# A change to a kernel

A Trainium2 kernel in raw Bass. Each change is traced through the code before it is run; then its result is given, and at the end why.

## The inputs

From the reference program:

~~~python
kernel_name = 'mk_perceiver_d1_seqx_r2_9a9650'
~~~

The reference program's inputs, by name, type and shape:

~~~text
x: float32 [16, 64, 512]
ctx_768: float32 [16, 1601, 384]
L0_xattn_ln1_g: float32 [512]
L0_xattn_ln1_b: float32 [512]
L0_xattn_ln2_g: float32 [384]
L0_xattn_ln2_b: float32 [384]
L0_xattn_Wq: float32 [512, 512]
L0_xattn_bq: float32 [512]
L0_xattn_Wk: float32 [384, 512]
L0_xattn_bk: float32 [512]
L0_xattn_Wv: float32 [384, 512]
L0_xattn_bv: float32 [512]
L0_xattn_Wo: float32 [512, 512]
L0_xattn_bo: float32 [512]
L0_attn_Wq: float32 [512, 512]
L0_attn_bq: float32 [512]
L0_attn_Wk: float32 [512, 512]
L0_attn_bk: float32 [512]
L0_attn_Wv: float32 [512, 512]
L0_attn_bv: float32 [512]
L0_attn_Wo: float32 [512, 512]
L0_attn_bo: float32 [512]
L0_attn_rel_emb: float32 [1023, 32]
L0_ffn_W1: float32 [2048, 512]
L0_ffn_b1: float32 [2048]
L0_ffn_W2: float32 [512, 2048]
L0_ffn_b2: float32 [512]
~~~

## The kernel

This version passes the check below. Parts that the changes do not touch are left out, as marked.

~~~python
from contextlib import ExitStack
import concourse.bass as bass
from concourse import mybir
F32 = mybir.dt.float32
F16 = mybir.dt.float16
BF16 = mybir.dt.bfloat16
ALU = mybir.AluOpType
ACT = mybir.ActivationFunctionType
AX = mybir.AxisListType
P = 128
def build_program(nc, A, out):
    B, L, D = A["x"].shape
    _, S, DC = A["ctx_768"].shape
    E = A["L0_xattn_Wq"].shape[1]
    ROWS = B * L
    NT = ROWS // P
    KD, KC, KE = D // P, DC // P, E // P
    FT = S // P
    TAIL = S - FT * P
    NJ = FT + 1
    NP = B // 2
    CH = 4
    NCH = (NJ + CH - 1) // CH
    NL = (NJ + 1) // 2
    LEAD = 6
    STATS_AT = [0, 2, 2, 2, 2, 2, 3]
    NB = (NJ + 1) // 2
    NK = FT * P + TAIL
    WARM = 20
    LF = 3
    SMALL_AT = 6
    SCALE = float(E) ** -0.5
    EPS = 1e-5
    ctx = ExitStack()
    with ctx:
        def sb(name, shape, dt=F32):
            return ctx.enter_context(nc.sbuf_tensor(name, shape, dt))
        def sem(name):
            return ctx.enter_context(nc.semaphore(name))
        bank = [ctx.enter_context(nc.psum_tensor(f"bank{i}", [P, 512], F32)) for i in range(2)]
        s_ps = ctx.enter_context(nc.psum_tensor("s_ps", [P, 2048], F32))
        scores_ps = [s_ps[:, 0:1024], s_ps[:, 1024:2048]]
        u_ps = ctx.enter_context(nc.psum_tensor("u_ps", [P, 512], F32))
        max_ps = ctx.enter_context(nc.psum_tensor("max_ps", [P, 512], F32))
        ones_f = sb("ones_f", [P, P])
        ident_f = sb("ident_f", [P, P])
        ident_h = sb("ident_h", [P, P], F16)
        minus_half = sb("minus_half", [P, 16])
        x_sb = sb("x_sb", [P, NT, D])
        VEC = {}
        rows = 0
        for key, n in (("xattn_ln1_g", KD), ("xattn_ln1_b", KD), ("xattn_bq", KE), ("xattn_bk", KE),
                       ("xattn_ln2_g", KC), ("xattn_ln2_b", KC), ("xattn_bv", KE), ("attn_bq", KD),
                       ("attn_bk", KD), ("ffn_b1", A["L0_ffn_b1"].shape[0] // P)):
            VEC[key] = (rows, n)
            rows += n
        NVEC = rows
        vec = sb("vec", [P, NVEC])
        vec_s = sb("vec_s", [P, NVEC])
        def cols(key, c):
            return vec_s[:, VEC[key][0] + c:VEC[key][0] + c + 1]
        def col(key, c):
            return vec[:, VEC[key][0] + c:VEC[key][0] + c + 1]
        yT_all = sb("yT_all", [P, KD, ROWS])
        cT = yT_all[:, 0:KC, :]
        u_const = sb("u_const", [P, KC])
        c_const = sb("c_const", [P, 1])
        cq = sb("cq", [P, NT])
        sv_vec = sb("sv_vec", [P, KE])
        AREA = 174 * 1024 - 64
        area = sb("area", [P, AREA // 4])
        def carve(at, shape, dt=F32):
            size = 1
            for n in shape[1:]:
                size *= n
            size *= mybir.dt.size(dt)
            assert at % 4 == 0 and at + size <= AREA, (at, size)
            v = area[0:shape[0], at // 4:(at + size + 3) // 4]
            v = v if dt == F32 else v.bitcast(dt)
            if len(shape) > 2:
                letters = "abcde"[:len(shape) - 1]
                v = v.rearrange(f"p ({' '.join(letters)}) -> p {' '.join(letters)}", **{l: n for l, n in zip(letters[1:], shape[2:])})
            return v, at + (size + 3) // 4 * 4
        at = 0
        wq, at = carve(at, [P, KD, E])
        wk, at = carve(at, [P, KC, E])
        wqT, at = carve(at, [P, KE, D])
        wkT, at = carve(at, [P, KE, DC + 1])
        wqk, at = carve(at, [P, KD, DC + 1])
        xwo, _ = carve(0, [P, KE, D])
        xwv, _ = carve(KD * E * 4, [P, KC, E])
        wvT, _ = carve((KD + KC) * E * 4, [P, KE, DC])
        DENSE_KEPT = at
        vec_rows, _ = carve(at, [NVEC, P])
        xwvo, at = carve(at, [P, KC, D])
        ln_st, ln_at = carve(at, [P, NT, 6])
        ln_mv, ln_at = carve(ln_at, [P, NT, 2])
        ln_ve, ln_at = carve(ln_at, [P, NT])
        ln_r, ln_at = carve(ln_at, [P, NT])
        abv, _ = carve(at, [P, D])
        xvo_bias, at = carve(at, [P, D])
        F = A["L0_ffn_b1"].shape[0]
        KF = F // P
        H = D // A["L0_attn_rel_emb"].shape[1]
        DH = D // H
        HC = P // DH
        HP = H // 2
        REL = 2 * L
        MAXP = (A["L0_attn_rel_emb"].shape[0] + 1) // 2
        rows16, _ = carve(at, [P, 5, H])
        rel_rows, at = carve(at, [REL, HC, DH])
        relT, at = carve(at, [P, REL])
        anti_f, at = carve(at, [P, P])
        xbo, at = carve(at, [P, D])
        abo, at = carve(at, [P, D])
        fb2, at = carve(at, [P, D])
        small, at = carve(at, [P, 80])
        DENSE_BIG = at
        WPIECE = 4 * F // 4
        wsum_raw, _ = carve(0, [P, 4, WPIECE])
        def pair(shape, dt=F32):
            nonlocal at
            v0, at = carve(at, shape, dt)
            v1, at = carve(at, shape, dt)
            return [v0, v1]
        a_sb, at = carve(at, [P, KC, ROWS])
        raw = pair([P, 2, NJ, DC])
        y, free = carve(at - 2 * NJ * DC * 4, [P, NT, D])
        padded, free = carve(free, [P, KC + KD + KE, 32])
        part_rows, free = carve(free, [P, 3, 512])
        assert free <= at
        xT = pair([P, 2, KC, CH * P])
        yw, _ = carve(at - 2 * KC * CH * P * 4, [P, D])
        pb, at = carve(at, [P, NK])
        NS = 2 * NJ
        st = pair([P, NS, 6])
        mv = pair([P, NS, 2])
        ve = pair([P, NS])
        rs = pair([P, NS])
        negmu = pair([P, NS])
        mx, at = carve(at, [P, NCH])
        mone, at = carve(at, [P, 1])
        mq, at = carve(at, [P, 1])
        ebias, at = carve(at, [P, 1])
        zs, at = carve(at, [P, 3])
        zt, at = carve(at, [P, 1])
        rz, at = carve(at, [P, 2])
        pT = yT_all[:, KC, :].rearrange("p (s k) -> p s k", k=P)
        NSLOT = ROWS // P
        at = 0
        awq, at = carve(at, [P, KD, D])
        awk, at = carve(at, [P, KD, D])
        awv, at = carve(at, [P, KD, D])
        awo, at = carve(at, [P, KD, D])
        cnat, at = carve(at, [P, DC])
        assert at <= DENSE_KEPT
        at = DENSE_BIG
        w1T, at = carve(at, [P, KD, F], F16)
        w2T, at = carve(at, [P, KF, D], F16)
        ln2_mv, at = carve(at, [P, NT, 2])
        ln2_r, at = carve(at, [P, NT])
        yn, at = carve(at, [P, D])
        yT, at = carve(at, [P, KD, P])
        q2T, at = carve(at, [P, KD, P])
        k2T, at = carve(at, [P, KD, P])
        v2, at = carve(at, [P, 2, D // 2])
        gs, at = carve(at, [P, H, REL])
        rsk, at = carve(at, [P, H, L])
        early_wraw = [carve(at + i * WPIECE * 4, [P, WPIECE])[0] for i in range(2)]
        ssb, at = carve(at, [P, H, L])
        psb, at = carve(at, [P, H, L])
        ptT, at = carve(at, [P, HP, P])
        ctxT, at = carve(at, [P, KD, P])
        zn, at = carve(at, [P, D])
        zh, at = carve(at, [P, KD, P], F16)
        zl, at = carve(at, [P, KD, P], F16)
        wneg, _ = carve(at, [P, WPIECE], F16)
        wter = [carve(at + (i + 1) * WPIECE * 2, [P, WPIECE], F16)[0] for i in range(3)]
        gf, at = carve(at, [P, KF, P])
        gh, at = carve(at, [P, KF, P], F16)
        gl, at = carve(at, [P, KF, P], F16)
        xb2, at = carve(at, [P, D])
        ot, at = carve(at, [P, D])
        xc, at = carve(at, [P, D])
        wraw = [None, None]
        for i in range(2):
            wraw[i], at = carve(at, [P, WPIECE])
        wraw += early_wraw
        def sm(a, n=1):
            return small[:, a:a + n]
        STAT1, MV1, VE1, RS1, STAT2, MV2, VE2, RS2 = 0, 6, 8, 9, 10, 16, 18, 19
        WSUM, WSCALE, WTHR, WNTHR, BMAX, FS, FINV, BEXP = 56, 28, 30, 32, 39, 40, 41, 42
        ksc = sm(48, KD)
        skew = nc.dram_tensor("skew", (P, H * REL), F32, kind="Internal").ap()
        ws, wr, ww = bank[0], bank[1], max_ps
        hbank = [s_ps[:, 512 * i:512 * (i + 1)] for i in range(HC)]
        gbank = [scores_ps[1][:, 0:512], scores_ps[1][:, 512:1024]]
        names = []
        names += ("consts_ready ident_ready padding_set vec_loaded vec_turned vec_ready wq_loaded "
                    "wk_loaded xvo_loaded").split()
        names += ("ln_stat ln_aggr ln_var ln_rstd ln_done xT_ready yT_out").split()
        names += ("query_weights_ps query_weights_out crow_ps cq_products cq_sums cq_ready folded_ps a_ready xvo_ps "
                    "xvo_taken padding_zeroed vectors_padded part_rows_ps part_rows_out").split()
        names += ("key_stats_done key_moments_done negmu_ready var_ready rstd_ready key_normed key_normed_v key_turned "
                    "turned_copied").split()
        names += ("chunk_scored chunk_max pair_max max_shifted exp_bias_ready exp_done sums_added reciprocal_ready "
                    "pt_turned pt_taken tile_weighted context_scaled").split()
        names += ("dense_loaded rows_loaded abv_loaded zeros_done anti_ready small_ps b1_step b1_max_step "
                    "small_step small_done wsum_done wthr_ready neg_done ternary_done turned_w_ps turned_w_taken "
                    "x_biased").split()
        names += ("xattn_ps xattn_taken residual_ready ln1_stats ln1_moments ln1_var ln1_rstd "
                    "y_ready y_turned yT_taken").split()
        names += ("q_ps q_taken k_ps k_taken v_ps v_taken relative_ps relative_taken skew_stored skew_loaded").split()
        names += ("att_scores_ps clip_done radd_done rowmax_done rowsub_done rowexp_done rowsum_done row_scale_step "
                    "probs_ready probs_turned probs_taken values_ps values_taken att_out_ps att_out_taken ln2_stats "
                    "ln2_moments ln2_var ln2_rstd z_ready residual2_ready").split()
        names += ("z_turned z_high_ready z_low_ready hidden_ps gelu_done gelu_high_ready gelu_low_ready0 "
                    "gelu_low_ready1 ffn_out_ps out_ready stored").split()
        s = {n: sem(n) for n in names}
        raw_loaded = [[sem(f"raw_loaded{b}{k}") for k in range(NL)] for b in range(2)]
        x_loaded = [sem(f"x_loaded{h}") for h in range(2)]
        wsum_loaded = [sem(f"wsum_loaded{i}") for i in range(4)]
        wraw_loaded = [sem(f"wraw_loaded{i}") for i in range(4)]
        ctx_in = A["ctx_768"]
        tb = [s_ps[:, 512 * i:512 * (i + 1)] for i in range(4)]
        xb3 = [bank[0], bank[1], max_ps]
        OUT_S = 3 * KE
        OUT_T = OUT_S + KE
        OUT_C = OUT_T + KD + 2
        XVO_TURNED, XVO_ROW = KE, KE + KC + 1
        WO_OUT = KE
        EXTRA = {j: ("fold", j) for j in range(KC)}
        EXTRA |= {KC + i: ("xvo", i) for i in range(XVO_ROW + 1)}
        PT_USES = [(k, q, g) for k in range(NP + 2) for q, g in ((k - 1, 0), (k - 2, NCH), (k - 1, 1), (k - 1, 2), (k - 1, 3))
                   if 0 <= q < NP]
        PT_COUNT = {(q, g): i for i, (k, q, g) in enumerate(PT_USES)}
        FBANK = [wr, ww, wr, ww]
        TURN_AT = [{"q": [0], "k": [1], "relative": [2, 3], "values": [4, 5], "att_o": [6, 7]},
                   {}, {"scores": [8], "xattn_o": [9], "y_turn": [10], "q": [11],
                             "att_values": [12, 13], "att_o": [14, 15]}]
        W_BUF = [2, 3, 0, 1, 0, 1, 0, 1]
        W_BEFORE = {4: 2, 5: 3, 6: 4, 7: 5}
        NW = 8
        def w_piece(i):
            if i < NW // 2:
                return A["L0_ffn_W1"].rearrange("(c p) e -> p c e", p=P)[:, 4 * i:4 * i + 4, :]
            return A["L0_ffn_W2"].rearrange("(c p) e -> p c e", p=P)[:, i - 4:i - 3, :]
        def at_least(eng, semaphore, value):
            if not (isinstance(value, int) and value <= 0):
                eng.wait_ge(semaphore, value)
        def stat_at(u, j):
            return 4 * (j // 2) + 2 * u + j % 2 if j < FT else 2 * FT + u
        POOL_NORMS = 3 * (NB - 1) + 2
        def tiles_of(b):
            return range(2 * b, min(2 * b + 2, NJ))
        def score_of(ch):
            return s_ps[:, ch * CH * P:(ch + 1) * CH * P] if ch < NCH - 1 else max_ps[:, 0:TAIL]
        tbank = [bank[0], bank[1], s_ps[:, 1536:2048]]
        def wait_alone(eng, semaphore, value):
            eng.wait_ge(s["ident_ready"], 1)
            eng.wait_ge(semaphore, value)
        out_rows = out.rearrange("b l d -> (b l) d")
        def rows(t):
            return slice(t * P, (t + 1) * P) if isinstance(t, int) else bass.ds(t * P, P)
        def tile(t):
            return x_sb[:, t, :] if isinstance(t, int) else x_sb[:, bass.ds(t, 1), :].squeeze(1)
        def run_dense(eng, step):
            for t in range(NT + LF):
                step(t, t < NT, 1 <= t <= NT, t >= LF)
        block = ctx.enter_context(nc.Block())
        @block.sync
        def _(sp):
# ... lines 273 to 278 left out
            def load_pair(p, k):
                b = p % 2
                for u in range(2):
                    if 2 * k < FT:
                        full = ctx_in[2 * p + u, 0:FT * P, :].rearrange("(p j) d -> p j d", j=FT)
                        sp.dma_start(raw[b][:, u, 2 * k:2 * k + 2, :], full[:, 2 * k:2 * k + 2, :]).then_inc(raw_loaded[b][k], 16)
                    else:
                        sp.dma_start(raw[b][0:TAIL, u, FT, :], ctx_in[2 * p + u, FT * P:S, :]).then_inc(raw_loaded[b][k], 16)
            def load_next(p, k):
                sp.wait_ge(s["tile_weighted"], NJ * (p - 2) + min(2 * k + 2, NJ))
                load_pair(p, k)
# ... lines 290 to 298 left out
            def load_for_sum(i):
                if i >= 4:
                    sp.wait_ge(s["wsum_done"], 2 * (i - 3))
                src = w_piece(i)
                sp.dma_start(wsum_raw[:, i % 4, :].rearrange("p (c e) -> p c e", c=src.shape[1]), src).then_inc(wsum_loaded[i % 4], 16)
# ... lines 304 to 321 left out
            def load_w(i):
                if i in W_BEFORE:
                    sp.wait_ge(s["ternary_done"], W_BEFORE[i] + 1)
                src = w_piece(i)
                sp.dma_start(wraw[W_BUF[i]].rearrange("p (c e) -> p c e", c=src.shape[1]), src).then_inc(wraw_loaded[W_BUF[i]], 16)
# ... lines 327 to 333 left out
            def skew_store(t):
                at_least(sp, s["radd_done"], t)
                sp.wait_ge(s["relative_taken"], HC * (t + 1))
                sp.dma_start(skew, gs.rearrange("p h r -> p (h r)")).then_inc(s["skew_stored"], 16)
            def skew_load(t):
                sp.wait_ge(s["skew_stored"], 16 * (t + 1))
                for v in range(2):
                    src = bass.AP(tensor=skew.tensor, offset=v * L * H * REL + L - 1, ap=[[H * REL - 1, L], [REL, H], [1, L]])
                    sp.dma_start(rsk[v * L:(v + 1) * L, :, :], src).then_inc(s["skew_loaded"], 16)
            def store(t):
                wait_alone(sp, s["out_ready"], t + 1)
                sp.dma_start(out_rows[rows(t), :], ot).then_inc(s["stored"], 16)
            def dense(t, proj, att, ffn):
                if proj:
                    skew_store(t)
                    skew_load(t)
                if t < 2:
                    for i in range(4 + 2 * t, 6 + 2 * t):
                        load_w(i)
                if ffn:
                    store(t - LF)
            run_dense(sp, dense)
            sp.wait_ge(s["stored"], 16 * NT)
        @block.gpsimd
        def _(pool):
# ... lines 359 to 368 left out
            def rstd(p, g):
                b, n = p % 2, 4 if g < NB - 1 else 2
                sl = slice(4 * g, 4 * g + n)
                pool.wait_ge(s["var_ready"], NB * p + g + 1)
                pool.tensor_tensor(rs[b][:, sl], ve[b][:, sl], minus_half[:, 0:n], ALU.pow).then_inc(s["rstd_ready"], 1)
                pool.wait_ge(s["negmu_ready"], NB * p + g + 1)
                pool.wait_ge(s["rstd_ready"], NB * p + g + 1)
            def norm(p, j, u):
                b, i, m = p % 2, stat_at(u, j), P if j < FT else TAIL
                pool.tensor_scalar(raw[b][0:m, u, j, :], raw[b][0:m, u, j, :], negmu[b][0:m, i:i + 1], rs[b][0:m, i:i + 1],
                                   ALU.add, ALU.mult).then_inc(s["key_normed"], 1)
            pool.affine_select(out=anti_f[:, :], in_=ones_f[:, :], compare_op=ALU.is_equal, fill=0.0, base=-(P - 1),
                               pattern=[[1, P]], channel_multiplier=1).then_inc(s["anti_ready"], 1)
            def with_bias(p):
                if p == 2:
                    pool.wait_ge(s["rows_loaded"], 16 * (HC + 3))
                    pool.wait_ge(s["xvo_taken"], WO_OUT + XVO_ROW)
                    pool.tensor_tensor(xbo, xbo, xvo_bias, ALU.add).then_inc(s["x_biased"], 1)
                else:
                    pool.wait_ge(s["x_biased"], 1)
                    for t in (2 * (p - 3), 2 * (p - 3) + 1):
                        pool.tensor_tensor(x_sb[:, t, :], x_sb[:, t, :], xbo, ALU.add).then_inc(s["x_biased"], 1)
# ... lines 391 to 399 left out
            def pw(a, b, t, var, done):
                pool.wait_ge(s[var], t + 1)
                pool.tensor_tensor(sm(b), sm(a), minus_half[:, 0:1], ALU.pow).then_inc(s[done], 1)
            pool.wait_ge(s["pt_taken"], len(PT_USES))
            def dense(t, proj, att, ffn):
                if proj:
                    pw(VE1, RS1, t, "ln1_var", "ln1_rstd")
                if att:
                    pool.wait_ge(s["ln2_var"], t)
                    pool.tensor_tensor(ln2_r[:, t - 1:t], sm(VE2), minus_half[:, 0:1], ALU.pow).then_inc(s["ln2_rstd"], 1)
                if ffn:
                    pool.wait_ge(s["att_out_taken"], t - LF + 1)
                    at_least(pool, s["out_ready"], t - LF)
                    pool.tensor_tensor(xb2, tile(t - LF), fb2, ALU.add).then_inc(s["residual2_ready"], 1)
            run_dense(pool, dense)
        @block.scalar
        def _(act):
# ... lines 417 to 424 left out
            def row_parts(i):
                act.wait_ge(s["part_rows_ps"], i + 1)
                src, m, n = ((u_ps, KC * 32, E), (max_ps, P, E), (u_ps, P, DC + 1))[i]
                act.copy(part_rows[0:m, i, 0:n], src[0:m, 0:n]).then_inc(s["part_rows_out"], 1)
# ... lines 429 to 440 left out
            def rows_out(h):
                for t in range(NT // 2 * h, NT // 2 * (h + 1)):
                    act.wait_ge(s["xT_ready"], t + 1)
                    act.copy(yT_all[:, :, t * P:(t + 1) * P], xb3[t % 3][:, :].rearrange("p (c r) -> p c r", c=KD)).then_inc(s["yT_out"], 1)
# ... lines 445 to 462 left out
            def magnitude(i, half):
                if half == 0:
                    act.wait_ge(wsum_loaded[i % 4], 16 * (i // 4 + 1))
                part = wsum_raw[:, i % 4, half * WPIECE // 2:(half + 1) * WPIECE // 2]
                act.activation(part, part, ACT.Abs, bias=0.0, scale=1.0, accum_out=sm(WSUM + 2 * i + half)).then_inc(s["wsum_done"], 1)
            def evacuate(p, j):
                c, m = NCH * p + j // CH, P if j < FT else TAIL
                if c == 1:
                    act.wait_ge(s["cq_sums"], NT)
                at_least(act, s["chunk_scored"], c - 1)
                for u in range(2):
                    i = 2 * (NJ * p + j) + u
                    act.wait_ge(s["key_turned"], i + 1)
                    act.copy(xT[c % 2][:, u, :, (j % CH) * P:(j % CH) * P + m],
                             tbank[i % 3][:, 0:KC * P].rearrange("p (c k) -> p c k", c=KC)[:, :, 0:m]).then_inc(s["turned_copied"], 1)
            def exps(q, part):
                act.wait_ge(s["exp_bias_ready"], q + 1)
                src, sl = ((s_ps[:, 0:CH * P], slice(0, CH * P)), (max_ps[:, 0:TAIL], slice(FT * P, NK)),
                           (s_ps[:, CH * P:FT * P], slice(CH * P, FT * P)))[part]
                act.activation(pb[:, sl], src, ACT.Exp, bias=ebias[:, :], scale=1.0,
                               accum_out=zs[:, part:part + 1]).then_inc(s["exp_done"], 1)
            def pt_out(q, g):
                n = min(CH, NJ - CH * g)
                act.wait_ge(s["pt_turned"], PT_COUNT[q, g] + 1)
                before = NJ * q + CH * g - NSLOT + n if g >= 2 else NJ * (q - 1) + (FT if g == 0 else NJ)
                at_least(act, s["tile_weighted"], before)
                o = CH * g % NSLOT
                m = P if n == CH else TAIL
                act.copy(pT[0:m, o:o + n, :], max_ps[0:m, 0:n * P].rearrange("p (s k) -> p s k", k=P)).then_inc(s["pt_taken"], 1)
            def context_out(r):
                act.wait_ge(s["pt_turned"], PT_COUNT[r, NCH] + 1)
                act.copy(cT[:, :, r * P:(r + 1) * P], max_ps[:, 0:KC * P].rearrange("p (c q) -> p c q", c=KC)).then_inc(s["pt_taken"], 1)
# ... lines 495 to 514 left out
            def gelus(t, f4s):
                for f4 in f4s:
                    act.wait_ge(s["hidden_ps"], 4 * t + f4 + 1)
                    if f4 % 2 == 0:
                        at_least(act, s["gelu_low_ready%d" % (f4 // 2)], t)
                    for f in range(4):
                        act.activation(gf[:, 4 * f4 + f, :], FBANK[f4][:, f * P:(f + 1) * P], ACT.Gelu, bias=col("ffn_b1", 4 * f4 + f),
                                       scale=1.0).then_inc(s["gelu_done"], 1)
            def row_exp(t):
                act.wait_ge(s["rowsub_done"], t + 1)
                act.activation(psb, ssb, ACT.Exp, bias=0.0, scale=1.0).then_inc(s["rowexp_done"], 1)
            def pt_out(t):
                for i in range(2):
                    act.wait_ge(s["probs_turned"], 2 * t + i + 1)
                    at_least(act, s["values_ps"], t)
                    act.copy(ptT[:, 4 * i:4 * i + 4, :].rearrange("p a b -> p (a b)"), gbank[i]).then_inc(s["probs_taken"], 1)
            def yT_out(t):
                act.wait_ge(s["y_turned"], t + 1)
                at_least(act, s["v_ps"], t)
                act.copy(yT.rearrange("p a b -> p (a b)"), ws[:, :]).then_inc(s["yT_taken"], 1)
            def q_out(t):
                act.wait_ge(s["q_ps"], t + 1)
                for m in range(KD):
                    act.activation(q2T[:, m, :], wr[:, m * P:(m + 1) * P], ACT.Identity, bias=col("attn_bq", m), scale=1.0).then_inc(s["q_taken"], 1)
            def k_out(t):
                if t == 0:
                    act.wait_ge(s["b1_step"], 2)
                act.wait_ge(s["k_ps"], t + 1)
                for m in range(KD):
                    act.activation(k2T[:, m, :], ww[:, m * P:(m + 1) * P], ACT.Identity, bias=ksc[:, m:m + 1],
                                   scale=DH ** -0.5).then_inc(s["k_taken"], 1)
            def g_out(t):
                act.wait_ge(s["relative_ps"], t + 1)
                at_least(act, s["skew_stored"], 16 * t)
                for h in (2, 3, 0, 1):
                    act.copy(gs[:, KD * h:KD * (h + 1), :].rearrange("p a b -> p (a b)"), hbank[h]).then_inc(s["relative_taken"], 1)
            def z_out(t):
                act.wait_ge(s["z_turned"], t + 1)
                at_least(act, s["hidden_ps"], 4 * t)
                act.copy(zh.rearrange("p a b -> p (a b)"), ww[:, :]).then_inc(s["z_high_ready"], 1)
            def turned_out(t, place):
                if t >= len(TURN_AT):
                    return
                for g in TURN_AT[t].get(place, []):
                    act.wait_ge(s["turned_w_ps"], g + 1)
                    i, half = g // 2, g % 2
                    src = u_ps[:, :].bitcast(F16)
                    if i < NW // 2:
                        act.copy(w1T[:, 2 * half:2 * half + 2, 4 * i * P:4 * (i + 1) * P], src.rearrange("p (o f) -> p o f", o=2)).then_inc(s["turned_w_taken"], 1)
                    else:
                        act.copy(w2T[:, 8 * half:8 * half + 8, (i - 4) * P:(i - 3) * P], src.rearrange("p (f o) -> p f o", f=8)).then_inc(s["turned_w_taken"], 1)
            def dense(t, proj, att, ffn):
                turned_out(t, "scores")
                turned_out(t, "xattn_o")
                if ffn:
                    z_out(t - LF)
                    gelus(t - LF, range(3))
                if proj:
                    yT_out(t)
                turned_out(t, "y_turn")
                if ffn:
                    gelus(t - LF, [3])
                if att:
                    row_exp(t - 1)
# ... lines 579 to 591 left out
        def _(pe):
# ... lines 593 to 616 left out
            def sum_parts(dst, i, m, n):
                pe.wait_ge(s["part_rows_out"], i + 1)
                for e in range(n):
                    ins = pe.matmul(dst[:, e:e + 1], part_rows[0:m, i, e * P:(e + 1) * P], ones_f[0:m, 0:1], start=True, stop=True)
                ins.then_inc(s["query_weights_ps"], 1)
# ... lines 622 to 628 left out
            def turn_rows(h):
                for t in range(NT // 2 * h, NT // 2 * (h + 1)):
                    pe.wait_ge(s["ln_done"], NT + t + 1)
                    at_least(pe, s["yT_out"], t - 2)
                    for c in range(KD):
                        ins = pe.transpose(xb3[t % 3][:, c * P:(c + 1) * P], y[:, t, c * P:(c + 1) * P], ident_f[:, :])
                    ins.then_inc(s["xT_ready"], 1)
            def query_constants():
                sum_parts(u_ps[:, 8:16], 2, P, KC)
                pe.matmul(u_ps[:, 16:17], part_rows[:, 2, DC:DC + 1].to_broadcast([P, P]), ones_f[:, 0:1], start=True,
                          stop=True).then_inc(s["query_weights_ps"], 1)
            def const_row():
                pe.wait_ge(s["query_weights_out"], OUT_T + KD)
                for c in range(KD):
                    ins = pe.matmul(tb[3][:, c * P:(c + 1) * P], wqk[:, c, DC:DC + 1].to_broadcast([P, P]), ident_f[:, :], start=True, stop=True)
                ins.then_inc(s["crow_ps"], 1)
            def fold(h, m, dst):
                if m == 0:
                    pe.wait_ge(s["yT_out"], NT // 2 * (h + 1))
                    pe.wait_ge(s["query_weights_out"], OUT_C)
                for c in range(KD):
                    ins = pe.matmul(dst[:, :], wqk[:, c, m * P:(m + 1) * P], yT_all[:, c, h * 512:(h + 1) * 512], start=(c == 0), stop=(c == KD - 1))
                ins.then_inc(s["folded_ps"], 1)
# ... lines 652 to 738 left out
            def weighted(q, j):
                b, m = q % 2, P if j < FT else TAIL
                if j == 0:
                    at_least(pe, s["context_scaled"], q)
                if j % CH == 0:
                    pe.wait_ge(s["pt_taken"], PT_COUNT[q, j // CH] + 1)
                for u in range(2):
                    ins = pe.matmul(u_ps[u * L:(u + 1) * L, 0:DC], pT[0:m, j % NSLOT, u * L:(u + 1) * L], raw[b][0:m, u, j, :],
                                    start=(j == 0), stop=(j == NJ - 1))
                ins.then_inc(s["tile_weighted"], 1)
            def small_sums(q):
                pe.wait_ge(s["pt_taken"], PT_COUNT[q, 1] + 1)
                pe.wait_ge(s["anti_ready"], 1)
                pe.wait_ge(s["rows_loaded"], 16 * (HC + 3))
                pe.matmul(max_ps[:, 0:REL], rel_rows.rearrange("r h d -> r (h d)"), anti_f[:, :], start=True, stop=True).then_inc(s["small_ps"], 1)
                pe.wait_ge(s["wsum_done"], 2 * NW)
                pe.matmul(max_ps[:, REL:REL + 2 * NW], ones_f[:, :], sm(WSUM, 2 * NW), start=True, stop=True).then_inc(s["small_ps"], 1)
                pe.wait_ge(s["b1_step"], 1)
                pe.transpose(max_ps[0:1, 2 * P:3 * P], sm(BMAX), ident_f[:, :]).then_inc(s["small_ps"], 1)
            def spread_b1():
                pe.wait_ge(s["b1_step"], 2)
                pe.wait_ge(s["small_done"], 1)
                pe.matmul(max_ps[:, 3 * P:3 * P + 2], ones_f[0:1, :], small[0:1, 44:46], start=True, stop=True).then_inc(s["small_ps"], 1)
            def turn_context(r):
                pe.wait_ge(s["pt_taken"], PT_COUNT[r, NCH])
                pe.wait_ge(s["context_scaled"], r + 1)
                for c in range(KC):
                    ins = pe.transpose(max_ps[:, c * P:(c + 1) * P], cnat[:, c * P:(c + 1) * P], ident_f[:, :])
                ins.then_inc(s["pt_turned"], 1)
# ... lines 768 to 797 left out
            def turn_w(t, place):
                if t >= len(TURN_AT):
                    return
                for g in TURN_AT[t].get(place, []):
                    i, half = g // 2, g % 2
                    pe.wait_ge(s["ternary_done"], i + 1)
                    at_least(pe, s["turned_w_taken"], g)
                    for b in range(8):
                        at = (b % 4) * D + (2 * half + b // 4) * P if i < NW // 2 else (8 * half + b) * P
                        ins = pe.transpose(u_ps[:, b * P // 2:(b + 1) * P // 2].bitcast(F16), wter[i % 3][:, at:at + P], ident_h[:, :])
                    ins.then_inc(s["turned_w_ps"], 1)
            def xattn_o(t):
                at_least(pe, s["att_out_taken"], t - 1)
                for c in range(KC):
                    ins = pe.matmul(ws[:, :], cT[:, c, rows(t)], xwvo[:, c, :], start=(c == 0), stop=(c == KC - 1))
                ins.then_inc(s["xattn_ps"], 1)
            def att_scores(t):
                pe.wait_ge(s["k_taken"], KD * (t + 1))
                pe.wait_ge(s["q_taken"], KD * (t + 1))
                at_least(pe, s["values_taken"], t)
                at_least(pe, s["probs_taken"], 2 * t)
                for c in range(KD):
                    for v in range(2):
                        for h in range(HC):
                            ins = pe.matmul(hbank[h][v * L:(v + 1) * L, c * L:(c + 1) * L], q2T[h * DH:(h + 1) * DH, c, v * L:(v + 1) * L],
                                            k2T[h * DH:(h + 1) * DH, c, v * L:(v + 1) * L], start=True, stop=True)
                ins.then_inc(s["att_scores_ps"], 1)
# ... lines 825 to 836 left out
            def att_turn(t):
                pe.wait_ge(s["probs_ready"], t + 1)
                for i in range(2):
                    for q in range(4):
                        hp = 4 * i + q
                        ins = pe.transpose(gbank[i][:, q * P:(q + 1) * P], psb[:, 2 * hp:2 * hp + 2, :].rearrange("p a b -> p (a b)"), ident_f[:, :])
                    ins.then_inc(s["probs_turned"], 1)
            def y_turn(t):
                pe.wait_ge(s["y_ready"], t + 1)
                for c in range(KD):
                    ins = pe.transpose(ws[:, c * P:(c + 1) * P], yn[:, c * P:(c + 1) * P], ident_f[:, :])
                ins.then_inc(s["y_turned"], 1)
# ... lines 849 to 860 left out
            def att_values(t):
                pe.wait_ge(s["probs_taken"], 2 * (t + 1))
                pe.wait_ge(s["v_taken"], t + 1)
                for c2 in range(KD // 2):
                    for v in range(2):
                        for h in range(HC):
                            for o in range(2):
                                ins = pe.matmul(hbank[o][h * DH:(h + 1) * DH, c2 * P + v * L:c2 * P + (v + 1) * L],
                                                v2[o * L:(o + 1) * L, v, c2 * P + h * DH:c2 * P + (h + 1) * DH],
                                                ptT[o * L:(o + 1) * L, 2 * h + c2, v * L:(v + 1) * L], start=True, stop=True)
                ins.then_inc(s["values_ps"], 1)
            def q_or_k(t, dst, w, done, ffn):
                pe.wait_ge(s["yT_taken"], t + 1)
                if ffn:
                    pe.wait_ge(s["gelu_done"], KF * (t - LF) + (12 if w is awq else 16))
                for m in range(KD):
                    for c in range(KD):
                        ins = pe.matmul(dst[:, m * P:(m + 1) * P], w[:, c, m * P:(m + 1) * P], yT[:, c, :], start=(c == 0), stop=(c == KD - 1))
                ins.then_inc(s[done], 1)
            def att_o(t):
                pe.wait_ge(s["values_taken"], t + 1)
                for c in range(KD):
                    ins = pe.matmul(ws[:, :], ctxT[:, c, :], awo[:, c, :], start=(c == 0), stop=(c == KD - 1))
                ins.then_inc(s["att_out_ps"], 1)
            def relative(t):
                pe.wait_ge(s["q_taken"], KD * (t + 1))
                at_least(pe, s["clip_done"], t)
                at_least(pe, s["probs_taken"], 2 * (t - 1))
                for c in range(KD):
                    for h in range(HC):
                        ins = pe.matmul(hbank[h][:, c * REL:(c + 1) * REL], q2T[h * DH:(h + 1) * DH, c, :], relT[h * DH:(h + 1) * DH, :],
                                        start=True, stop=True)
                ins.then_inc(s["relative_ps"], 1)
            def values(t):
                pe.wait_ge(s["q_taken"], KD * (t + 1))
                for v in range(2):
                    for c in range(KD):
                        w = awv[:, c, :].rearrange("p (c o n) -> p o c n", o=2, n=P)
                        for o in range(2):
                            ins = pe.matmul(wr[o * L:(o + 1) * L, v * (D // 2):(v + 1) * (D // 2)], yT[:, c, v * L:(v + 1) * L], w[:, o, :, :],
                                            start=(c == 0), stop=(c == KD - 1))
                ins.then_inc(s["v_ps"], 1)
            def z_turn(t):
                pe.wait_ge(s["z_ready"], t + 1)
                for c in range(KD):
                    ins = pe.transpose(ww[:, c * P:(c + 1) * P], zn[:, c * P:(c + 1) * P], ident_f[:, :])
                ins.then_inc(s["z_turned"], 1)
            def dense(t, proj, att, ffn):
# ... lines 909 to 911 left out
                if ffn:
                    z_turn(t - LF)
                if proj:
                    xattn_o(t)
                turn_w(t, "xattn_o")
                if ffn:
                    if t == LF:
                        pe.wait_ge(s["turned_w_taken"], NW)
                    ffn_in(t - LF, range(3))
                if proj:
                    pe.wait_ge(s["xattn_taken"], t + 1)
                    y_turn(t)
                turn_w(t, "y_turn")
                if ffn:
                    ffn_in(t - LF, [3])
                if proj:
                    at_least(pe, s["v_taken"], t)
# ... lines 929 to 932 left out
                if ffn:
                    ffn_out(t - LF, [0, 1])
                if proj and not ffn:
                    values(t)
# ... lines 937 to 950 left out
                if ffn:
                    ffn_out(t - LF, [2])
                if att:
                    att_o(t - 1)
                if ffn:
                    ffn_out(t - LF, [3])
                turn_w(t, "att_o")
            run_dense(pe, dense)
        @block.vector
        def _(dve):
# ... lines 961 to 973 left out
                if j % 2 or j == NJ - 1:
                    g = j // 2
                    sl = slice(4 * g, 4 * g + (4 if g < NB - 1 else 2))
                    dve.wait_ge(s["key_moments_done"], 2 * (w + 1))
                    dve.tensor_scalar(ve[b][:, sl], mv[b][:, sl, 1], EPS, None, ALU.add).then_inc(s["var_ready"], 1)
                    dve.tensor_scalar(negmu[b][:, sl], mv[b][:, sl, 0], -1.0, None, ALU.mult).then_inc(s["negmu_ready"], 1)
            dve.wait_ge(s["vec_turned"], 1)
            dve.tensor_copy(vec[:, :], max_ps[:, 0:NVEC]).then_inc(s["vec_ready"], 1)
            dve.tensor_scalar(vec_s[:, :], max_ps[:, 0:NVEC], SCALE, None, ALU.mult).then_inc(s["vec_ready"], 1)
            dve.wait_ge(s["padding_zeroed"], 1)
            for at, key in ((0, "xattn_ln2_b"), (KC, "xattn_ln1_b")):
                row, n = VEC[key]
                dve.tensor_copy(padded[:, at:at + n, 0], max_ps[:, row:row + n]).then_inc(s["vectors_padded"], 1)
            for u in range(2):
                dve.memset(mv[u][:, :, :], 1.0).then_inc(s["padding_set"], 1)
            def row_stats(i, h):
                src = (x_sb, y)[i]
                half = range(NT // 2 * h, NT // 2 * (h + 1))
                for t in half:
                    if i == 0:
                        dve.wait_ge(x_loaded[h], 16 * (NT // 2))
                    else:
                        dve.wait_ge(s["ln_done"], t + 1)
                    dve.bn_stats(ln_st[:, t, :], src[:, t, :]).then_inc(s["ln_stat"], 1)
                for t in half:
                    dve.wait_ge(s["ln_stat"], NT * i + t + 1)
                    dve.bn_aggr(ln_mv[:, t, :], ln_st[:, t, :]).then_inc(s["ln_aggr"], 1)
                dve.wait_ge(s["ln_aggr"], NT * i + half[-1] + 1)
                dve.tensor_scalar(ln_ve[:, half[0]:half[-1] + 1], ln_mv[:, half[0]:half[-1] + 1, 1], EPS, None, ALU.add).then_inc(s["ln_var"], 1)
            def row_norm(i, h):
                src = (x_sb, y)[i]
                dve.wait_ge(s["ln_rstd"], 2 * i + h + 1)
                for t in range(NT // 2 * h, NT // 2 * (h + 1)):
                    dve.tensor_scalar(y[:, t, :], src[:, t, :], ln_mv[:, t, 0:1], ln_r[:, t:t + 1], ALU.subtract,
                                      ALU.mult).then_inc(s["ln_done"], 1)
            row_stats(0, 0)
            row_stats(0, 1)
            row_norm(0, 0)
            row_stats(1, 0)
            row_norm(0, 1)
            row_stats(1, 1)
            row_norm(1, 0)
            row_norm(1, 1)
            for w in range(LEAD):
                stats(w)
            def weights(h, c, src):
                dve.wait_ge(s["folded_ps"], KC * h + c + 1)
                dve.tensor_scalar(a_sb[:, c, h * 512:(h + 1) * 512], src[:, :], u_const[:, c:c + 1], cols("xattn_ln2_g", c), ALU.add,
                                  ALU.mult).then_inc(s["a_ready"], 1)
            def query_constants():
                dve.wait_ge(s["crow_ps"], 1)
                dve.wait_ge(s["ln_done"], 2 * NT)
                for t in range(NT):
                    at_least(dve, s["cq_sums"], t)
                    dve.tensor_tensor_reduce(yw, y[:, t, :], tb[3][:, :], 1.0, 0.0, ALU.mult, ALU.add, cq[:, t:t + 1]).then_inc(s["cq_sums"], 1)
                dve.wait_ge(s["cq_sums"], NT)
                dve.wait_ge(s["query_weights_out"], OUT_C)
                dve.tensor_scalar(cq[:, :], cq[:, :], c_const[:, :], SCALE, ALU.add, ALU.mult).then_inc(s["cq_ready"], 1)
            query_constants()
            for c in range(KC):
                weights(0, c, tb[c])
            def own_norm(p, g):
                b, i = p % 2, stat_at(1, 2 * g + 1)
                dve.wait_ge(s["negmu_ready"], NB * p + g + 1)
                dve.wait_ge(s["rstd_ready"], NB * p + g + 1)
                dve.tensor_scalar(raw[b][:, 1, 2 * g + 1, :], raw[b][:, 1, 2 * g + 1, :], negmu[b][:, i:i + 1], rs[b][:, i:i + 1], ALU.add,
                                  ALU.mult).then_inc(s["key_normed_v"], 1)
            def chunk_max(p, ch):
                dve.wait_ge(s["chunk_scored"], NCH * p + ch + 1)
                dve.tensor_reduce(mx[:, ch:ch + 1], score_of(ch), AX.X, ALU.max).then_inc(s["chunk_max"], 1)
            def exp_bias(p):
                dve.wait_ge(s["chunk_max"], NCH * (p + 1))
                dve.tensor_reduce(mone[:, :], mx[:, :], AX.X, ALU.max).then_inc(s["pair_max"], 1)
                dve.wait_ge(s["cq_ready"], 1)
                dve.wait_ge(s["pair_max"], p + 1)
                dve.tensor_scalar(mq[:, :], mone[:, :], cq[:, p:p + 1], None, ALU.add).then_inc(s["max_shifted"], 1)
                dve.wait_ge(s["max_shifted"], p + 1)
                dve.tensor_scalar(ebias[:, :], mq[:, :], cq[:, p:p + 1], -1.0, ALU.subtract, ALU.mult).then_inc(s["exp_bias_ready"], 1)
            def reciprocal(q):
                dve.wait_ge(s["exp_done"], 3 * (q + 1))
                dve.tensor_reduce(zt[:, :], zs[:, :], AX.X, ALU.add).then_inc(s["sums_added"], 1)
                dve.wait_ge(s["sums_added"], q + 1)
                dve.reciprocal(rz[:, q % 2:q % 2 + 1], zt[:, :]).then_inc(s["reciprocal_ready"], 1)
            def context(r):
                dve.wait_ge(s["tile_weighted"], NJ * (r + 1))
                dve.wait_ge(s["reciprocal_ready"], r + 1)
                at_least(dve, s["pt_turned"], PT_COUNT[r - 1, NCH] + 1 if r >= 1 else 0)
                dve.tensor_scalar(cnat, u_ps[:, 0:DC], rz[:, r % 2:r % 2 + 1], None, ALU.mult).then_inc(s["context_scaled"], 1)
            chain = [0]
            def link(ins):
                chain[0] += 1
                ins.then_inc(s["small_step"], 1)
                dve.wait_ge(s["small_step"], chain[0])
            def small_values():
                dve.wait_ge(s["small_ps"], 3)
                dve.tensor_copy(relT, max_ps[:, 0:REL]).then_inc(s["small_done"], 1)
                for w in range(2):
                    link(dve.tensor_reduce(sm(WSCALE + w), max_ps[:, REL + NW * w:REL + NW * (w + 1)], AX.X, ALU.add))
                dve.tensor_reduce(small[0:1, 44:45], max_ps[0:1, 2 * P:3 * P], AX.X, ALU.max).then_inc(s["b1_max_step"], 1)
                dve.tensor_reduce(small[0:1, 45:46], max_ps[0:1, 2 * P:3 * P], AX.X, ALU.max).then_inc(s["b1_max_step"], 1)
                dve.wait_ge(s["b1_max_step"], 2)
                dve.tensor_scalar(ksc[:, :], vec[:, VEC["attn_bk"][0]:VEC["attn_bk"][0] + KD], DH ** -0.5, None, ALU.mult).then_inc(s["b1_step"], 1)
                link(dve.tensor_scalar(sm(WTHR, 2), sm(WSCALE, 2), 1.0 / (F * D), 1e-8, ALU.mult, ALU.max))
                dve.tensor_scalar(sm(WNTHR, 2), sm(WTHR, 2), -0.5, None, ALU.mult).then_inc(s["wthr_ready"], 1)
                dve.wait_ge(s["wthr_ready"], 1)
                dve.tensor_scalar(sm(WTHR, 2), sm(WTHR, 2), 0.5, None, ALU.mult).then_inc(s["wthr_ready"], 1)
            def scale_of_hidden():
                INT = mybir.dt.int32
                dve.wait_ge(s["small_ps"], 4)
                link(dve.tensor_scalar(sm(BEXP), max_ps[:, 3 * P:3 * P + 1], float(D), None, ALU.add))
                link(dve.tensor_scalar(sm(BEXP).bitcast(INT), sm(BEXP).bitcast(INT), 0x7F800000, None, ALU.bitwise_and))
                link(dve.tensor_scalar(sm(FS).bitcast(INT), sm(BEXP).bitcast(INT), -1.0, float((127 + 14 + 127) << 23), ALU.mult, ALU.add))
                link(dve.tensor_scalar(sm(FINV).bitcast(INT), sm(BEXP).bitcast(INT), 1.0, float(-(14 << 23)), ALU.mult, ALU.add))
            dve.tensor_reduce(sm(BMAX), vec[:, VEC["ffn_b1"][0]:VEC["ffn_b1"][0] + KF], AX.X, ALU.max, apply_absolute_value=True).then_inc(s["b1_step"], 1)
            own_norm(0, 0)
            for p in range(NP + 2):
                q, r = p - 1, p - 2
                for b in range(NB):
                    if 0 <= q < NP and b == 0:
                        chunk_max(q, 2)
                        chunk_max(q, 3)
                        exp_bias(q)
                    if p < NP and b in (3, 5):
                        chunk_max(p, (b - 3) // 2)
                    if p == SMALL_AT and b == 5:
                        scale_of_hidden()
                    first = NJ * p + LEAD + sum(STATS_AT[:b])
                    for w in range(first, min(first + STATS_AT[b], NJ * NP)):
                        stats(w)
                    for j in tiles_of(b):
                        if p == 0 and j in EXTRA and EXTRA[j][0] == "fold":
                            weights(1, EXTRA[j][1], (u_ps, max_ps)[j % 2])
                    if p == SMALL_AT and b == 4:
                        small_values()
                    if 0 <= r and b == 1:
                        context(r)
                    if 0 <= q < NP and b == 2:
                        reciprocal(q)
                    pn, g = (p, b + 1) if b < NB - 1 else (p + 1, 0)
                    if pn < NP and g < NB - 1:
                        own_norm(pn, g)
            def ternary(i):
                dve.wait_ge(s["wthr_ready"], 2)
                dve.wait_ge(wraw_loaded[W_BUF[i]], 16 * (W_BUF[:i + 1].count(W_BUF[i])))
                at_least(dve, s["ternary_done"], i)
                dve.tensor_scalar(wneg, wraw[W_BUF[i]], sm(WNTHR + i // 4), None, ALU.is_lt).then_inc(s["neg_done"], 1)
                dve.wait_ge(s["neg_done"], i + 1)
                at_least(dve, s["turned_w_ps"], 2 * (i - 2))
                dve.scalar_tensor_tensor(out=wter[i % 3], in0=wraw[W_BUF[i]], scalar=sm(WTHR + i // 4), in1=wneg, op0=ALU.is_gt,
                                         op1=ALU.subtract).then_inc(s["ternary_done"], 1)
            dve.wait_ge(s["pt_taken"], len(PT_USES))
            def layer_norm(t, src, dst, stat, mvc, vec_, rsc, names):
                a, b, c_, d_, e_ = names
                dve.bn_stats(sm(stat, 6), src).then_inc(s[a], 1)
                wait_alone(dve, s[a], t + 1)
                dve.bn_aggr(sm(mvc, 2), sm(stat, 6)).then_inc(s[b], 1)
                dve.wait_ge(s[b], t + 1)
                dve.tensor_scalar(sm(vec_), sm(mvc + 1), EPS, None, ALU.add).then_inc(s[c_], 1)
                dve.wait_ge(s[d_], t + 1)
                dve.tensor_scalar(dst, src, sm(mvc), sm(rsc), ALU.subtract, ALU.mult).then_inc(s[e_], 1)
            def softmax_a(t):
                dve.wait_ge(s["att_scores_ps"], t + 1)
                at_least(dve, s["rowexp_done"], t)
                dve.tensor_scalar(ssb.rearrange("p (h c) b -> p h (c b)", h=HC), s_ps[:, :].rearrange("p (h n) -> p h n", h=HC)[:, :, 0:KD * L], 1e5, -1e5, ALU.min, ALU.max).then_inc(s["clip_done"], 1)
                dve.wait_ge(s["clip_done"], t + 1)
                dve.wait_ge(s["skew_loaded"], 32 * (t + 1))
                dve.tensor_tensor(ssb, ssb, rsk, ALU.add).then_inc(s["radd_done"], 1)
                dve.wait_ge(s["radd_done"], t + 1)
                dve.tensor_reduce(rows16[:, 0, :], ssb, AX.X, ALU.max).then_inc(s["rowmax_done"], 1)
                dve.wait_ge(s["rowmax_done"], t + 1)
                dve.tensor_tensor(ssb, ssb, rows16[:, 0, :].unsqueeze(2).to_broadcast([P, H, L]), ALU.subtract).then_inc(s["rowsub_done"], 1)
            def softmax_b(t):
                dve.wait_ge(s["rowexp_done"], t + 1)
                dve.tensor_reduce(rows16[:, 1, :], psb, AX.X, ALU.add).then_inc(s["rowsum_done"], 1)
                dve.wait_ge(s["rowsum_done"], t + 1)
                def lk(ins, i):
                    ins.then_inc(s["row_scale_step"], 1)
                    dve.wait_ge(s["row_scale_step"], 5 * t + i)
                lk(dve.reciprocal(rows16[:, 2, :], rows16[:, 1, :]), 1)
                lk(dve.tensor_tensor(rows16[:, 3, :], rows16[:, 1, :], rows16[:, 2, :], ALU.mult), 2)
                lk(dve.tensor_scalar(rows16[:, 3, :], rows16[:, 3, :], 1e-8, None, ALU.add), 3)
                lk(dve.reciprocal(rows16[:, 4, :], rows16[:, 3, :]), 4)
                lk(dve.tensor_tensor(rows16[:, 4, :], rows16[:, 4, :], rows16[:, 2, :], ALU.mult), 5)
                dve.tensor_tensor(psb, psb, rows16[:, 4, :].unsqueeze(2).to_broadcast([P, H, L]), ALU.mult).then_inc(s["probs_ready"], 1)
            def x1(t):
                dve.wait_ge(s["x_biased"], t + 2)
                dve.wait_ge(s["xattn_ps"], t + 1)
                dve.tensor_tensor(xc, tile(t), ws[:, :], ALU.add).then_inc(s["xattn_taken"], 1)
                dve.wait_ge(s["xattn_taken"], t + 1)
                dve.tensor_tensor(tile(t), xc, abo, ALU.add).then_inc(s["residual_ready"], 1)
                layer_norm(t, xc, yn, STAT1, MV1, VE1, RS1, ("ln1_stats", "ln1_moments", "ln1_var", "ln1_rstd", "y_ready"))
            def x2(t):
                dve.wait_ge(s["residual_ready"], t + 1)
                dve.wait_ge(s["att_out_ps"], t + 1)
                dve.tensor_tensor(tile(t), tile(t), ws[:, :], ALU.add).then_inc(s["att_out_taken"], 1)
                dve.wait_ge(s["att_out_taken"], t + 1)
                dve.bn_stats(sm(STAT2, 6), tile(t)).then_inc(s["ln2_stats"], 1)
                dve.wait_ge(s["ln2_stats"], t + 1)
                dve.bn_aggr(ln2_mv[:, t, :], sm(STAT2, 6)).then_inc(s["ln2_moments"], 1)
                dve.wait_ge(s["ln2_moments"], t + 1)
                dve.tensor_scalar(sm(VE2), ln2_mv[:, t, 1:2], EPS, None, ALU.add).then_inc(s["ln2_var"], 1)
            def z_norm(t):
                dve.wait_ge(s["ln2_rstd"], t + 1)
                at_least(dve, s["z_turned"], t)
                dve.tensor_scalar(zn, tile(t), ln2_mv[:, t, 0:1], ln2_r[:, t:t + 1], ALU.subtract, ALU.mult).then_inc(s["z_ready"], 1)
            def gelu_parts(t, half):
                sl = slice(KF // 2 * half, KF // 2 * (half + 1))
                dve.wait_ge(s["gelu_done"], KF * t + KF // 2 * (half + 1))
                if half == 0:
                    at_least(dve, s["ffn_out_ps"], t)
                dve.tensor_scalar(gh[:, sl, :], gf[:, sl, :], sm(FS), None, ALU.mult).then_inc(s["gelu_high_ready"], 1)
                dve.wait_ge(s["gelu_high_ready"], 2 * t + half + 1)
                dve.scalar_tensor_tensor(out=gl[:, sl, :], in0=gf[:, sl, :], scalar=sm(FS), in1=gh[:, sl, :], op0=ALU.mult,
                                         op1=ALU.subtract).then_inc(s["gelu_low_ready%d" % half], 1)
            def ctx_out(t):
                dve.wait_ge(s["values_ps"], t + 1)
                dve.tensor_copy(ctxT.rearrange("p (c o) r -> p o c r", o=2),
                                s_ps[:, 0:1024].rearrange("p (o x) -> p o x", o=2)[:, :, 0:2 * P].rearrange("p o (c r) -> p o c r", r=P)).then_inc(s["values_taken"], 1)
            def v_out(t):
                dve.wait_ge(s["v_ps"], t + 1)
                dve.tensor_tensor(v2, wr[:, :].rearrange("p (v x) -> p v x", v=2), abv[:, 0:D // 2].unsqueeze(1).to_broadcast([P, 2, D // 2]),
                                  ALU.add).then_inc(s["v_taken"], 1)
            def z_low(t):
                dve.wait_ge(s["z_high_ready"], t + 1)
                dve.tensor_tensor(zl.rearrange("p a b -> p (a b)"), ww[:, :], zh.rearrange("p a b -> p (a b)"), ALU.subtract).then_inc(s["z_low_ready"], 1)
            def result(t):
                dve.wait_ge(s["ffn_out_ps"], t + 1)
                dve.wait_ge(s["residual2_ready"], t + 1)
                at_least(dve, s["stored"], 16 * t)
                dve.scalar_tensor_tensor(out=ot, in0=u_ps[:, :], scalar=sm(FINV), in1=xb2, op0=ALU.mult, op1=ALU.add).then_inc(s["out_ready"], 1)
            def dense(t, proj, att, ffn):
                if ffn:
                    z_low(t - LF)
                if proj:
                    x1(t)
                if t == 0:
                    ternary(0)
                if att:
                    softmax_a(t - 1)
                if t < 3:
                    ternary((1, 4, 6)[t])
                if ffn:
                    gelu_parts(t - LF, 0)
                    gelu_parts(t - LF, 1)
                if att:
                    softmax_b(t - 1)
                    ctx_out(t - 1)
                if t in (1, 2):
                    ternary(2 * t + 3)
                if t == 0:
                    dve.wait_ge(s["abv_loaded"], 32)
                if proj:
                    v_out(t)
                if t == 0:
                    ternary(2)
                    ternary(3)
                if att:
                    x2(t - 1)
                if 0 <= t + 1 - LF < NT:
                    z_norm(t + 1 - LF)
                if ffn:
                    result(t - LF)
            run_dense(dve, dense)
def kernel(**inputs):
    import numpy as _np
    import concourse.bacc as _bacc
    from concourse import mybir as _mybir
    from concourse.bass_utils import run_bass_kernel_spmd as _run
    nc = _bacc.Bacc("TRN2", target_bir_lowering=False, num_devices=1)
    arrays, args = {}, {}
    for name, a in inputs.items():
        a = _np.ascontiguousarray(a)
        arrays[f"in_{name}_dram"] = a
        args[name] = nc.dram_tensor(f"in_{name}_dram", a.shape, _mybir.dt.from_np(a.dtype), kind="ExternalInput").ap()
    out = nc.dram_tensor("out_dram", inputs["x"].shape, _mybir.dt.float32, kind="ExternalOutput").ap()
    build_program(nc, args, out)
    return _run(nc, [arrays], core_ids=[0]).results[0]["out_dram"]
~~~

## The check

Each version is built for the chip and then run in the instruction-level simulator with its race detector on. The run must end, and the outputs must be finite and agree with the reference within bounds. A version can fail by a data race, a semaphore race, a deadlock, NaN or inf, wrong values, a read of memory that it has not written, or a refusal by the build. The simulator fills memory that was never written with NaN and refuses most reads of bytes that still belong to an earlier tile.

## Change 1, to the kernel above

~~~diff
--- before.py
+++ after.py
@@ -27,7 +27,7 @@
     NB = (NJ + 1) // 2
     NK = FT * P + TAIL
     WARM = 20
-    LF = 3
+    LF = 8
     SMALL_AT = 6
     SCALE = float(E) ** -0.5
     EPS = 1e-5
~~~

### Trace

1. The diff has one hunk: `LF = 3` becomes `LF = 8`. It alters the trip count in `run_dense` (`range(NT + LF)`), the `ffn` flag (`t >= LF`), every `t - LF` tile index, and the DVE guard `0 <= t + 1 - LF < NT`. No carve, shape, bank or semaphore name depends on it. The buffers reached are `x_sb`, `ln2_mv`, `ln2_r`, `VE2` in `small`, `zn`, `xb2`, `wr`, `ww` and `u_ps`.

2. Sizes. `P = 2*L` follows from `v * L` halves covering a tile. `a_sb[:, c, h * 512:(h + 1) * 512]` for two halves gives ROWS = 1024, so NT = NP = 8. Before: trips 0..10, ffn in 3..10. After: trips 0..15, proj 0..7, att 1..8, ffn 8..15. No trip has proj and ffn together; only t = 8 has att and ffn.

3. Does postponed ffn lose per-tile state? `x_sb`, `ln2_mv[:, t, :]` and `ln2_r[:, t:t + 1]` have one slot for each of the 8 tiles. `xb2` is formed from `tile(t - LF)` after `att_out_taken >= t - LF + 1`, and tile 0 is not rewritten after `x2(0)`. This closes.

4. Does `z_turn(0)` at t = 8 overwrite live PSUM? It waits `z_ready >= 1`. DVE issues `z_norm(0)` in trip 7 after `v_out(7)`, so `wr` holding v(7) has been read. The last `k_out(7)` read of `ww` is covered by `att_scores(7)`, if its left-out call precedes `z_turn`; that line of `dense` is not printed, and its relation to t is not changed by LF. For later tiles, `z_norm(T+1-LF)` follows `gelu_parts(T-LF, 1)`, which waits `gelu_done`; `ww` is free.

5. Can the counts deadlock? At trip 8, `z_norm(1)` waits `ln2_rstd >= 2`, posted by Pool in trip 2. `result(0)` waits `residual2_ready >= 1`, which Pool posts in trip 8 after its `ln2_var >= 8`, from DVE `x2(7)`, earlier in DVE's trip. `store(0)` runs in SP trip 8. At trip 15 `result(7)` waits `stored >= 112`, from seven stores. No cycle appears in the printed lines; `ffn_in` and `ffn_out` are partly unseen.

6. `values(t)` now takes the `proj and not ffn` branch for trips 3..7. It waits `q_taken >= KD*(t+1)`, and the next `q_or_k` follows `at_least(pe, s["v_taken"], t)`. `v_out(t)` follows `ctx_out(t-1)`, which waits `values_ps`, so `v2` is not overwritten under `att_values(t-1)`. This closes.

7. The single-slot scratch `sm(VE2)` is the remaining place. `x2(t)` writes it and posts `ln2_var`; Pool reads it through `pool.tensor_tensor(ln2_r[:, t - 1:t], sm(VE2), ...)`. What keeps the next `x2` behind Pool's read? `x2` itself has no `ln2_rstd` wait.

8. Middle trip, DVE t = 4: before `x2(3)`, `x1(4)` waits `ln1_rstd >= 5`. Pool posts that with `pw` in its trip 4, behind its trip 3 read for tile 2. The Trainium skill's PSUM page calls the GpSimd queue strict FIFO, although the GPSIMD page notes that cores may run apart; the increment marks completion over all cores. The later completion reaches DVE, so this order holds as far as trip 7, where `x1(7)` covers the read for tile 5.

9. Last att trip, t = 8: there is no `x1`. Before `x2(7)` overwrites `VE2`, Pool's trip 7 read for tile 6, which follows `ln2_var >= 7`, must be done. With LF = 3, DVE's trip 7 ended with `result(4)`, waiting `residual2_ready >= 5`; Pool issued that after the tile 6 read. With LF = 8 there is no `result` in trip 7, and `z_norm(0)` waits only `ln2_rstd >= 1`.

10. DVE's remaining waits before that write are `z_high_ready`, `att_scores_ps`, `rowexp_done`, `skew_loaded`, `gelu_done`, `values_ps`, `residual_ready`, `att_out_ps` and DVE's own counters. These come from ACT, PE, SP or DVE; their printed producers wait on nothing posted by Pool's tile 6 read or later. The first relevant Pool result, `z_norm(1)` or `result(0)`, comes after `x2(7)`. Pool's read and DVE's write of column 18 of `small` are therefore unordered.

11. Weighing: indices, PSUM reuse and progress close where printed. The missing edge on `VE2` exists on every schedule, even if Pool usually reads in time so values would be right. The forecast is a reported data race between Pool reading and DVE writing `sm(VE2)` in `x2(7)`.

Verdict before the run: it fails with a data race (chance of passing: 7 in 100).

### Result

The version failed with a data race.

~~~text
RaceCondition: Single-core race (core 0)
WRITE(area) without proper synchronization with prior op READ(area) which is Pool instruction #254, but this WRITE is only synchronized with Pool instructions through #253.
Prior Instruction I-790 :  PL TensorTensor wait:S[ln2_var]>=7 out=[dt.float32@area_set+20974:[[44528, 128], [1, 1]]] in=[dt.float32@area_set+12698:[[44528, 128], [1, 1]], dt.float32@minus_half_set:[[16, 128], [1, 1]]] op=AluOpType.pow  update:S[ln2_rstd]++1
Current Instruction I-8697 : DVE TensorScalarPtr wait:S[ln2_moments]>=8 out=[dt.float32@area_set+12698:[[44528, 128], [1, 1]]] in=[dt.float32@area_set+20967:[[44528, 128], [1, 1]], 0.00001] op0=AluOpType.add reverse0=False op1=AluOpType.bypass reverse1=False apply_transpose=False is_tensor_scalar_addr=False is_scalar_tensor_tensor=False is_tensor_tensor_scan=False negate_second_output=False  update:S[ln2_var]++1
~~~

## Trying a fix

Step 9 found this fault. Pool #254, I-790, is its tile 6 read of area+12698, `sm(VE2)`, under `ln2_var>=7`; I-8697 is the `x2(7)` write. DVE is ordered only through #253. `LF = 8` removed the trip 7 `result`; `x2` needs its own `ln2_rstd` wait.

~~~diff
--- before.py
+++ after.py
@@ -1171,4 +1171,5 @@
                 dve.wait_ge(s["ln2_stats"], t + 1)
                 dve.bn_aggr(ln2_mv[:, t, :], sm(STAT2, 6)).then_inc(s["ln2_moments"], 1)
+                at_least(dve, s["ln2_rstd"], t)
                 dve.wait_ge(s["ln2_moments"], t + 1)
                 dve.tensor_scalar(sm(VE2), ln2_mv[:, t, 1:2], EPS, None, ALU.add).then_inc(s["ln2_var"], 1)
~~~

Before `x2(t)` writes `sm(VE2)`, `ln2_rstd >= t` now covers Pool's tile t-1 read; for `x2(7)` that is the seventh increment, I-790. Its producer needs `ln2_var >= 7` and `ln1_var >= 8`, both posted earlier by DVE, so no cycle follows. The next `ln2_rstd` increment is ordered after this wait. Space is unchanged. The remaining risk is a second lost ordering in the partly left-out feed-forward code, which the first report hid. Chance of passing: 87 in 100.

The patched version passed the check.

The run confirms that the added `ln2_rstd` wait removes the reported race and brings no deadlock; the patched version was not run on a chip. It cures the fault and keeps `LF = 8`. For `x2(1)` to `x2(6)` the wait repeats an order that `x1` already gives; only `x2(7)` lacked it. DVE gives up its freedom to pass Pool's read there. The printed `sm(VE1)` reuse has its own `ln1_rstd` wait.

## Why change 1 failed

The rule, from the code: reusing a one-column scratch needs an edge from Pool's completed read to DVE's next write. With `LF = 3`, `result(4)` supplied the last one, as a side effect of its wait for `residual2_ready`.

A chip is exposed too. The Trainium skill's architecture page says engines run independently and unsynced access to one memory is a real hazard; a late read would give tile 6 tile 7's variance.

The trace in hindsight. Steps 7 to 9 decided it, and they hold: `x2` has no `ln2_rstd` wait, `x1` covers the earlier tiles, and `x2(7)` is left open. Step 10 reaches the right conclusion but wrongly offers `z_norm(1)` as a first relevant wait. Its `ln2_rstd >= 2` counts only the reads for tiles 0 and 1, so only `result(0)`, whose `residual2_ready` comes after the tile 6 read in Pool's order, would cover that read. Step 1 gives its list of buffers as complete, but the feed-forward steps also use `zh`, `zl`, `gf`, `gh`, `gl` and `ot`, and it omits PE's `if t == LF` wait; neither bears on this fault. The addresses agree: `ln2_mv[:, 7, 1:2]` at 20967 puts `ln2_r` at 20968, so 20974 is tile 6.

Steps 4 and 5 rested partly on left-out lines of `dense`, `ffn_in` and `ffn_out`. The patched version's pass settles those doubts about `ww` and progress for the simulator only.

To carry over. When a pipeline lag changes, list for each single-slot scratch the cross-engine wait that frees it in the first, middle and last trips. Check whether that wait belonged to a stage which the new lag moves later, above all in the trip where another stage has already ended.
